# A change to a kernel

A Trainium2 kernel in raw Bass. Each change is traced through the code before it is run; then its result is given, and at the end why.

## The inputs

From the reference program:

~~~python
kernel_name = 'mk_gnn_preln_d2_gnn_r8_4cc603'
~~~

The reference program's inputs, by name, type and shape:

~~~text
x: float32 [6250, 64]
src: int32 [206250]
dst: int32 [206250]
edge_attr_16: float32 [206250, 16]
edge_weight: float32 [206250]
L0_gnn_ew1: float32 [145, 128]
L0_gnn_eb1: float32 [128]
L0_gnn_ew2: float32 [128, 128]
L0_gnn_eb2: float32 [128]
L0_gnn_nw1: float32 [192, 128]
L0_gnn_nb1: float32 [128]
L0_gnn_nw2: float32 [128, 64]
L0_gnn_nb2: float32 [64]
L1_gnn_W1: float32 [64, 128]
L1_gnn_a_src1: float32 [1, 4, 32]
L1_gnn_a_dst1: float32 [1, 4, 32]
L1_gnn_b1: float32 [128]
L1_gnn_W2: float32 [128, 64]
L1_gnn_a_src2: float32 [1, 1, 64]
L1_gnn_a_dst2: float32 [1, 1, 64]
L1_gnn_b2: float32 [64]
~~~

## The kernel

This version passes the check below. Parts that the changes do not touch are left out, as marked.

~~~python
import concourse.bass as bass
from concourse import mybir
from contextlib import ExitStack, contextmanager
F32 = mybir.dt.float32
BF16 = mybir.dt.bfloat16
I32 = mybir.dt.int32
ALU = mybir.AluOpType
ACT = mybir.ActivationFunctionType
AX = mybir.AxisListType
P = 128
N_NODES, N_EDGES = 6250, 206250
F_IN, F_HID, F_EDGE, CUTOFF = 64, 128, 16, 5.0
HEADS, CH, OUT_DIM, SLOPE = 4, 32, 64, 0.2
NT = -(-N_NODES // P)
NB = NT + 1
LANE_BITS = 7
COLS = -(-N_EDGES // P // 52) * 52
U = 4
GE = P * U
GE_BITS = 9
GROUPS = (N_EDGES + NT * (GE - 1)) // GE + 1
ROW_GROUPS = GROUPS + 12
CHUNK_BITS = 7
CHUNKS = (N_EDGES + NT * (P - 1)) // P + 1
SUPER = -(-CHUNKS // U)
ROW_CHUNKS = SUPER * U
BATCH = 26
REC = F_EDGE + 4
KX = F_EDGE + 2
ZW = F_HID + 4
BIG = float(2 ** 100)
PEEL = 8
UNROLL = 4
CODE = 16
CODE_WORDS = CODE // 2
SLOTS = 8
MAX_STEPS, LOGIT_STEPS, SLOT_STEPS = 10, 4, 6
NO_GROUP = GROUPS + 1
Z_SPARE = (NO_GROUP + 1) * GE
Z_ROWS = Z_SPARE + SLOTS * GE
N_WEIGHTS = 19
LAYERS = ((HEADS, CH), (1, OUT_DIM))
LINEAR = COLS * P
STORED = LINEAR + GE
BATCHES = [range(n, min(n + 4, NT)) for n in range(0, NT, 4)]
def part_words(heads):
    return -(-3 * heads // 2)
def row_words(heads, ch):
    return part_words(heads) + heads * (ch + 1)
class Group:
    def __init__(self, i, off, before):
        self.i, self.off, self.before = i, off, before
        self.at = off if i is None else i + off
    def slot(self, n):
        return self.off % n
    def done(self, per=1):
        n = per * (self.before + self.off + 1)
        return n if self.i is None else self.i * per + n
    def uses(self, slots, per):
        earlier = (self.before - self.slot(slots) + slots - 1) // slots
        n = per * (earlier + self.off // slots + 1)
        return n if self.i is None else self.i * (per // slots) + n
    def back(self, n):
        return Group(self.i, self.off - n, self.before)
    def exists(self):
        return self.i is not None or self.off >= 0
def pipelined(eng, items, depth, step, before=0, peel=PEEL, unroll=UNROLL, each_round=None):
    def lookup(i, t):
        def group_of(stage):
            if i is None and not 0 <= t - stage < items:
                return None
            return Group(i, t - stage, before)
        return group_of
# ... lines 74 to 82 left out
    for t in range(peel + rounds * unroll, items + depth):
        step(lookup(None, t))
def edge_pipeline(eng, items, depth, step, each_round=None):
    pipelined(eng, items, depth, step, peel=SLOTS, unroll=SLOTS, each_round=each_round)
def attention_pipeline(eng, depth, step, layer, each_round=None):
    pipelined(eng, GROUPS, depth, step, layer * GROUPS, peel=2 * SLOTS, unroll=SLOTS, each_round=each_round)
class Chain:
    def __init__(self, eng, sem):
        self.eng, self.sem, self.count, self.shift = eng, sem, 0, 0
    def __call__(self, ins):
        self.count += 1
        ins.then_inc(self.sem, 1)
        self.eng.wait_ge(self.sem, self.shift + self.count)
    @contextmanager
    def loop(self, times, per):
        first = self.count
        with self.eng.Fori(0, times) as i:
            self.shift = i * per
            yield i
        assert self.count - first == per
        self.shift, self.count = 0, first + times * per
def gnn_kernel(nc, x, ids_in, src_in, dst_next, rec_in, ew1, eb1, ew2, eb2, nw1, nb1, nw2, nb2,
               W1, a_src1, a_dst1, b1, W2, a_src2, a_dst2, b2, out):
    ctx = ExitStack()
    with ctx:
        def sb(name, shape, dt=F32):
            return ctx.enter_context(nc.sbuf_tensor(name, shape, dt))[tuple(slice(None) for _ in shape)]
        def sem(name):
            return ctx.enter_context(nc.semaphore(name))
        def dram(name, shape, dt=F32):
            return nc.dram_tensor(name, shape, dt, kind="Internal").ap()
# ... lines 114 to 136 left out
        lane_rest = sb("lane_rest", [P, 1])
        spare = sb("spare", [P, SLOTS * U])
        signs_at = sb("signs_at", [P, NB + 1])
        picks = [sb(f"pick{n}", [CODE + 3 * h, h, P], BF16) for n, (h, _) in enumerate(LAYERS)]
        lower = sb("lower", [P, P])
        ones = sb("ones", [P, P])
        ones3 = sb("ones3", [3, P], BF16)
        zero = sb("zero", [P, 1])
        w_edge = sb("w_edge", [KX, F_HID])
        w_dist = sb("w_dist", [1, F_HID])
        w_src = sb("w_src", [F_IN, F_HID])
        w_dst = sb("w_dst", [F_IN, F_HID])
        w_mid = sb("w_mid", [F_HID, F_HID])
        b_mid = sb("b_mid", [1, F_HID])
        b_rest = sb("b_rest", [1, F_HID])
        b_part = sb("b_part", [1, 3, F_HID], BF16)
        b_rows = sb("b_rows", [3, F_HID], BF16)
        w_node_h = sb("w_node_h", [F_IN, F_HID])
        w_node_a = sb("w_node_a", [F_HID, F_HID])
        w_out = sb("w_out", [F_HID, F_IN])
        nb1_col = sb("nb1_col", [F_HID, 1])
        nb2_row = sb("nb2_row", [P, F_IN])
        gat_w = [sb("gat_w1", [F_IN, F_HID]), sb("gat_w2", [F_HID, OUT_DIM])]
# ... lines 160 to 187 left out
        ARENA = 22200
        arena = sb("arena", [P, ARENA])
        def carve(start, shape, dt=F32):
            words = 1
            for n in shape:
                words *= n
            words = words if dt != BF16 else words // 2
            v = arena[:, start:start + words]
            assert start + words <= ARENA, (start, shape)
            if dt != F32:
                v = v.bitcast(dt)
            names = " ".join("abcd"[:len(shape)])
            kw = {"abcd"[n]: shape[n] for n in range(len(shape))}
            return v.rearrange(f"p ({names}) -> p {names}", **kw), start + words
        at = 0
        dst_i, at = carve(at, [COLS], I32)
        next_i, at = carve(at, [COLS], I32)
        bucket, at = carve(at, [COLS])
        hit, at = carve(at, [COLS])
        scan0, at = carve(at, [COLS])
        pos_f, at = carve(at, [COLS])
        scan1, pos_i = next_i.bitcast(F32), dst_i
        group_no, at = carve(at, [ROW_CHUNKS])
        reached, at = carve(at, [ROW_CHUNKS])
        stage, at = carve(at, [BATCH, REC])
        where, at = carve(at, [BATCH], I32)
        where2, at = carve(at, [BATCH], I32)
        place_c, at = carve(at, [BATCH], I32)
        lane_node, at = carve(at, [ROW_CHUNKS])
        blank, at = carve(at, [U, ZW])
        own_dst, at = carve(ARENA - NT * F_HID, [NT, F_HID])
        src_i = tab[:, NT * F_IN:NT * F_IN + COLS].bitcast(I32)
        key, src_hit, src_scan, place = (acc[:, k * COLS:(k + 1) * COLS] for k in range(4))
        place_i = src_hit.bitcast(I32)
        own_src = tab[:, 0:NT * F_HID].rearrange("p (t f) -> p t f", f=F_HID)
        at = 0
        xr, at = carve(at, [4, U, REC])
        rows, at = carve(at, [4, U, P], I32)
        own_hot, at = carve(at, [4, U, P])
        x_t, at = carve(at, [2, GE])
        slot_in, at = carve(at, [4, U], I32)
        slot, at = carve(at, [SLOTS, U], I32)
        lane_i, at = carve(at, [4, U], I32)
        beyond, at = carve(at, [U])
        to_spare, at = carve(at, [U])
        z_out, at = carve(at, [SLOTS, U, ZW])
        assert at <= 6 * COLS + 2 * ROW_CHUNKS
        at = 0
        z_in, at = carve(at, [SLOTS, U, ZW])
        hot, at = carve(at, [4, U, P], BF16)
        hot_f, at = carve(at, [4, U, P])
        hot_t, at = carve(at, [2, GE])
        mid_e, at = carve(at, [2, GE])
        msg, at = carve(at, [2, U, F_HID])
        own_here, at = carve(at, [4, F_HID])
        agg = acc[:, 0:NT * F_HID].rearrange("p (t f) -> p t f", f=F_HID)
        at = 0
        mid_t, at = carve(at, [2, GE])
        at = 0
        a_hot, at = carve(at, [SLOTS, U, P], BF16)
        a_hot_f, at = carve(at, [4, U, P])
        turned, at = carve(at, [SLOTS, 2, GE], BF16)
        lane_int, at = carve(at, [4, U], I32)
        lane_bits, at = carve(at, [4, U, CODE], I32)
        ids, at = carve(at, [SLOTS, 2, U], I32)
        neg_lane, at = carve(at, [4, U])
        lane_gap, at = carve(at, [2, U, P], BF16)
        logit, at = carve(at, [4, U * HEADS])
        logit2, at = carve(at, [4, U * HEADS])
        part_max, at = carve(at, [4, HEADS])
        new_max, at = carve(at, [4, HEADS])
        new_shift, at = carve(at, [4, HEADS])
        shrink, at = carve(at, [SLOTS, HEADS])
        left, at = carve(at, [4, HEADS])
        look, at = carve(at, [4, 3 * 2 * HEADS], BF16)
        g_rows, at = carve(at, [SLOTS, U * (CODE_WORDS + row_words(*LAYERS[0]))])
        g_msg, at = carve(at, [4, U * (F_HID + HEADS)])
        ps_all = ctx.enter_context(nc.psum_tensor("ps_all", [P, 8 * 512], F32))[:, :]
        ps = [ps_all[:, 512 * n:512 * (n + 1)] for n in range(8)]
        s = {}
        def S(name):
            if name not in s:
                s[name] = sem(name)
            return s[name]
        block = ctx.enter_context(nc.Block())
        class Rounds:
            def __init__(self, eng, engine, table, top, back, count):
                self.eng, self.engine, self.table, self.top, self.back, self.count = eng, engine, table, top, back, count
            def load(self, i):
                _, self.values = nc.values_load_multi_w_load_instructions(
                    self.table[0:1, bass.ds(i - self.back, self.count)], engines=(self.engine,), min_val=0, max_val=self.top,
                    skip_runtime_bounds_check_because="counts of comparisons, and starts that a minimum bounds")
            def of(self, g):
                if g.i is None:
                    return self.eng.value_load(self.table[0:1, bass.ds(g.at, 1)], min_val=0, max_val=self.top)
                return self.values[g.off + self.back]
        def four(engine, table, g, top):
            _, values = nc.values_load_multi_w_load_instructions(
                table[0:1, bass.ds(g.at * U, U)], engines=(engine,), min_val=0, max_val=top,
                skip_runtime_bounds_check_because="counts of comparisons, and starts that a minimum bounds")
            return values
        @block.sync
        def _(sp):
            sp.dma_start(xs, x.rearrange("(t p) f -> p t f", p=P)).then_inc(S("x_in"), 16)
            sp.dma_start(dst_i, ids_in[1:2, 0:LINEAR].rearrange("a (p j) -> p (a j)", p=P)).then_inc(S("dst_in"), 16)
            sp.dma_start(next_i, dst_next.rearrange("(p j) -> p j", p=P)).then_inc(S("next_in"), 16)
            sp.dma_start(src_i, src_in.rearrange("(p j) -> p j", p=P)).then_inc(S("src_in"), 16)
            loads = [
                (w_src, ew1[0:F_IN, :]), (w_dst, ew1[F_IN:2 * F_IN, :]),
                (w_edge[0:F_EDGE, :], ew1[2 * F_IN:2 * F_IN + F_EDGE, :]),
                (w_dist, ew1[2 * F_IN + F_EDGE:, :]),
                (w_edge[KX - 1:KX, :], eb1.rearrange("(a n) -> a n", a=1)),
                (w_mid, ew2), (b_mid, eb2.rearrange("(a n) -> a n", a=1)),
                (w_node_h, nw1[0:F_IN, :]), (w_node_a, nw1[F_IN:, :]), (w_out, nw2),
# ... lines 302 to 309 left out
                (att_d[1], a_dst2.rearrange("a h c -> a (h c)").broadcast_to([P, OUT_DIM])),
            ]
            assert len(loads) == N_WEIGHTS + 1
            for to, what in loads:
                sp.dma_start(to, what).then_inc(S("weights_in"), 16)
            sp.wait_ge(S("b_part_ready"), 1)
            sp.dma_start(b_rows, b_part.rearrange("a k f -> a (k f)")).then_inc(S("rows_in"), 16)
            sp.dma_start(w_edge[KX - 2:KX - 1, :], w_dist).then_inc(S("rows_in"), 16)
            sp.wait_ge(S("blanks_known"), 1)
            sp.wait_ge(S("blank_set"), 2)
            sp.dma_start(pos_d[LINEAR:, :].rearrange("(p u) w -> p (u w)", p=P), blank[:, 0, 0:U].bitcast(I32)).then_inc(S("tail_out"), 16)
            with sp.Fori(0, NB) as t:
                to = sp.value_load(blank_at[0:1, bass.ds(t, 1)], min_val=0, max_val=NO_GROUP * GE)
# ... lines 323 to 327 left out
            def load_chunks(of):
# ... lines 329 to 333 left out
                if g.back(4).exists():
# ... lines 335 to 337 left out
                    sp.sem_inc(S("sp_go"), 1)
                    sp.wait_ge(S("slot_step"), g.back(4).done(SLOT_STEPS))
                    sp.sem_inc(S("sp_go"), 1)
                for u in range(U):
                    sp.dma_start(xr[:, r, u, :], rec_d[bass.ds(firsts[u], P), :]).then_inc(S(f"rec_in{r}"), 16)
                    sp.dma_start(rows[:, r, u], ids_d[1:2, bass.ds(firsts[u], P)].broadcast_to([P, P])
                                 ).then_inc(S(f"rec_in{r}"), 16)
                    sp.dma_start(slot_in[:, r, u:u + 1], pos_d[bass.ds(firsts[u], P), :]).then_inc(S(f"rec_in{r}"), 16)
            edge_pipeline(sp, SUPER, 0, load_chunks)
            for k in range(SLOTS):
                sp.wait_ge(S(f"z_put{k}"), 16 * U * -(-(SUPER - k) // SLOTS))
            sp.wait_ge(S("z_done"), SUPER)
            sp.wait_ge(S("z_ready"), SUPER)
            sp.wait_ge(S("slot_step"), SUPER * SLOT_STEPS)
            starts = Rounds(sp, mybir.EngineType.SP, first_row, NO_GROUP * GE, 0, SLOTS)
            def load_z(of):
# ... lines 354 to 385 left out
                attention_pipeline(sp, 0, load_ids, n, firsts.load)
            sp.wait_ge(S("out_ready"), 1)
            sp.dma_start(out.rearrange("(t p) f -> p t f", p=P), hs).then_inc(S("out_done"), 16)
            sp.wait_ge(S("out_done"), 16)
        @block.gpsimd
        def _(pool):
            pool.memset(ident, 0.0).then_inc(S("const0"), 1)
            pool.memset(lower, 1.0).then_inc(S("const0"), 1)
            pool.memset(ones, 1.0).then_inc(S("const0"), 1)
            pool.memset(blank, 0.0).then_inc(S("const0"), 1)
            pool.wait_ge(S("const0"), 4)
            pool.memset(blank[:, :, F_HID:F_HID + 1], -1.0).then_inc(S("blank_set"), 2)
            pool.affine_select(out=ident, in_=ident, compare_op=ALU.not_equal, fill=1.0, base=0,
# ... lines 399 to 401 left out
            pool.iota(lanes, [[1, P]], base=0, channel_multiplier=0,
                      allow_small_or_imprecise_dtypes=True).then_inc(S("const1"), 1)
            pool.iota(group_no, [[1, ROW_CHUNKS]], base=0, channel_multiplier=0,
                      allow_small_or_imprecise_dtypes=True).then_inc(S("const1"), 1)
            pool.iota(lane_no, [[0, CODE]], base=0, channel_multiplier=1).then_inc(S("const1"), 1)
            pool.iota(lane_col, [[0, 1]], base=0, channel_multiplier=1,
                      allow_small_or_imprecise_dtypes=True).then_inc(S("const1"), 1)
            pool.iota(spare, [[P, SLOTS * U]], base=Z_SPARE, channel_multiplier=1,
                      allow_small_or_imprecise_dtypes=True).then_inc(S("const1"), 1)
            for pick in picks:
                pool.memset(pick, 0.0).then_inc(S("pick0"), 1)
            pool.wait_ge(S("pick0"), 2)
            for n, (heads, _) in enumerate(LAYERS):
                for part in range(3):
                    pool.affine_select(out=picks[n], in_=picks[n], compare_op=ALU.not_equal, fill=1.0,
                                       base=-CODE - heads * part, pattern=[[-1, heads], [0, P]],
                                       channel_multiplier=1).then_inc(S("picks_ready"), 1)
                    pool.wait_ge(S("picks_ready"), 3 * n + part + 1)
            pool.wait_ge(S("copied_d"), 32)
            pool.wait_ge(S("order_known"), 1)
# ... lines 422 to 427 left out
            with pool.Else():
                pool.wait_ge(S("base_ready"), 1)
                link = Chain(pool, S("sort_step"))
                def do(ins):
                    link(ins)
                    pool.sem_inc(S("pool_go"), 1)
# ... lines 434 to 452 left out
                with pool.Fori(0, COLS // BATCH) as i:
                    pool.dma_start(stage.rearrange("p j w -> p (j w)"), recs[:, bass.ds(i * (BATCH * REC), BATCH * REC)]
                                   ).then_inc(S("stage_in"), 16)
                    pool.tensor_copy(where, pos_i[:, bass.ds(i * BATCH, BATCH)]).then_inc(S("where_ready"), 1)
                    pool.tensor_copy(place_c, place_i[:, bass.ds(i * BATCH, BATCH)]).then_inc(S("where_ready"), 1)
                    pool.wait_ge(S("where_ready"), 3 * i + 2)
                    pool.sem_inc(S("pool_go"), 1)
# ... lines 460 to 462 left out
                    pool.sem_inc(S("pool_go"), 1)
# ... lines 464 to 476 left out
                    for part in ("put_rec", "put_src", "put_dst", "put_pos"):
                        pool.wait_ge(S(part), i * (16 * BATCH) + 16 * BATCH)
                        pool.sem_inc(S("pool_go"), 1)
                pool.sem_inc(S("ordered"), 1)
            pool.wait_ge(S("blanked"), 16 * NB)
            def put(of):
                g = of(4)
                if g is not None:
                    pool.wait_ge(S("z_ready"), g.done())
                    pool.wait_ge(S("slot_step"), g.done(SLOT_STEPS))
                    pool.sem_inc(S("pool_go"), 1)
                    for u in range(U):
                        pool.indirect_dma_start(
                            z_s, bass.IndirectOffsetOnAxis(ap=slot[:, g.slot(SLOTS), u:u + 1], axis=0),
                            z_out[:, g.slot(SLOTS), u, :], None).then_inc(S(f"z_put{g.slot(SLOTS)}"), 16)
            edge_pipeline(pool, SUPER, 4, put)
            src_buckets = Rounds(pool, mybir.EngineType.Pool, src_bucket, NT - 1, 0, SLOTS)
            def own_products(of):
                g = of(0)
                if g is None:
                    return
                b = src_buckets.of(g)
                if g.back(4).exists():
                    pool.wait_ge(S("hidden1"), g.back(4).done())
                    pool.sem_inc(S("pool_go"), 1)
                pool.tensor_copy(own_here[:, g.slot(4), :], own_src[:, bass.ds(b, 1), :].rearrange("p a f -> p (a f)")
                                 ).then_inc(S("own_here_ready"), 1)
            edge_pipeline(pool, GROUPS, 0, own_products, src_buckets.load)
            for n, (heads, ch) in enumerate(LAYERS):
                row = row_words(heads, ch)
                pool.wait_ge(S("table_out"), 16 * (n + 1))
                step = CODE_WORDS + row
                def gather_rows(of):
# ... lines 510 to 517 left out
                    pool.sem_inc(S("pool_go"), 1)
# ... lines 519 to 525 left out
        def _(act):
# ... lines 527 to 533 left out
            def own_copies(b):
                m = len(BATCHES[b]) * F_HID
                cols = slice(b * 4, b * 4 + len(BATCHES[b]))
                act.wait_ge(S("own_done"), b + 1)
                act.activation(own_dst[:, cols, :].rearrange("p t f -> p (t f)"), ps[2 + b % 2][:, 0:m], ACT.Copy).then_inc(S("own_copied"), 1)
                act.activation(own_src[:, cols, :].rearrange("p t f -> p (t f)"), ps[4][:, 0:m], ACT.Copy).then_inc(S("own_copied"), 1)
            act.wait_ge(S("bucket_ready"), 1)
            for t in range(NB + 1):
# ... lines 542 to 544 left out
            for b, tiles in enumerate(BATCHES):
                n = len(tiles) * P
                act.wait_ge(S("own_t"), b + 1)
                act.activation(tile_t[0:F_IN, b % 2, 0, 0:n], ps[b % 2][0:F_IN, 0:n], ACT.Copy).then_inc(S("own_tt"), 1)
                if b > 0:
                    own_copies(b - 1)
            own_copies(len(BATCHES) - 1)
            def bring(of):
                g = of(3)
                if g is not None:
                    act.wait_ge(S("z_done"), g.done())
                    if g.back(SLOTS).exists():
                        act.wait_ge(S(f"z_put{g.slot(SLOTS)}"), g.back(SLOTS).uses(SLOTS, 16 * U))
                    act.activation(z_out[:, g.slot(SLOTS), :, 0:F_HID], ps[2 + g.slot(2)].rearrange("p (u f) -> p u f", u=U), ACT.Copy
                                   ).then_inc(S("z_ready"), 1)
                g = of(1)
                if g is not None:
                    act.wait_ge(S("x_transposed"), g.done())
                    if g.back(2).exists():
                        act.wait_ge(S("z_done"), g.back(2).done())
                    act.activation(x_t[0:KX, g.slot(2), :], ps[g.slot(2)][0:KX, :], ACT.Copy).then_inc(S("x_t_ready"), 1)
            edge_pipeline(act, SUPER, 3, bring)
            def edge_mlp(of):
                g = of(3)
                if g is not None:
                    act.wait_ge(S("hidden2"), g.done())
                    if g.back(2).exists():
                        act.wait_ge(S("summed"), g.back(2).done())
                    act.activation(msg[:, g.slot(2)].rearrange("p u f -> p (u f)"), ps[4 + g.slot(2)], ACT.Silu
                                   ).then_inc(S("message_ready"), 1)
                g = of(2)
                if g is not None:
                    act.wait_ge(S("hidden1"), g.done())
                    if g.back(2).exists():
                        act.wait_ge(S("hidden2"), g.back(2).done())
                    act.activation(mid_e[:, g.slot(2), :], ps[2 + g.slot(2)], ACT.Silu).then_inc(S("mid_ready"), 1)
                g = of(1)
                if g is not None:
                    act.wait_ge(S("hot_turned"), g.done())
                    if g.back(2).exists():
                        act.wait_ge(S("hidden1"), g.back(2).done())
                    act.activation(hot_t[:, g.slot(2), :], ps[g.slot(2)][:, 0:GE // 2].bitcast(BF16), ACT.Copy).then_inc(S("hot_t_ready"), 1)
            edge_pipeline(act, GROUPS, 3, edge_mlp)
            for b, tiles in enumerate(BATCHES):
                n = len(tiles) * P
                act.wait_ge(S("node_t"), b + 1)
                if b > 1:
                    act.wait_ge(S("node_mid"), b - 1)
                act.activation(tile_t[0:F_IN, b % 2, 0, 0:n], ps[b % 2][0:F_IN, 0:n], ACT.Copy).then_inc(S("node_tt"), 1)
                act.activation(tile_t[:, b % 2, 1, 0:n], ps[2 + b % 2][:, 0:n], ACT.Copy).then_inc(S("node_tt"), 1)
                act.wait_ge(S("node_mid"), b + 1)
                if b > 1:
# ... lines 597 to 600 left out
            for n, (heads, ch) in enumerate(LAYERS):
# ... lines 602 to 604 left out
                for b, tiles in enumerate(BATCHES):
                    m = len(tiles) * P
                    act.wait_ge(S("gat_t"), before + b + 1)
                    if b > 1:
                        act.wait_ge(S("gat_mm"), before + b - 1)
                    act.activation(tile_t[0:k_in, b % 2, 0, 0:m], ps[b % 2][0:k_in, 0:m], ACT.Copy).then_inc(S("gat_tt"), 1)
                def attend(of):
                    g = of(5)
# ... lines 613 to 655 left out
        def _(pe):
# ... lines 657 to 686 left out
            pe.wait_ge(S("tile_groups_ready"), 1)
            pe.matmul(ps[6][0:NB, 8:11], lower[0:NB, 0:NB], tile_groups, start=True, stop=True).then_inc(S("tile_starts"), 1)
            lone = ROW_CHUNKS // 4
            pe.wait_ge(S("reached_ready"), 1)
# ... lines 691 to 704 left out
            pe.wait_ge(S("reached_ready"), 3)
            pe.matmul(ps[2][:, 0:ROW_GROUPS], ones[0:NT, :], reached[0:NT, 0:ROW_GROUPS], start=True, stop=True
                      ).then_inc(S("tables_shown"), 1)
            pe.wait_ge(S("rows_in"), 32)
            pe.wait_ge(S("chunks_ready"), 1)
            def bring(of):
                g = of(2)
                if g is not None:
                    r = g.slot(2)
                    tiles = four(mybir.EngineType.PE, chunk_tile, g, NT - 1)
                    pe.wait_ge(S("x_t_ready"), g.done())
                    pe.wait_ge(S("own_hot_ready"), g.done())
                    if g.back(2).exists():
                        pe.wait_ge(S("z_ready"), g.back(2).done())
                    for u in range(U):
                        pe.matmul(ps[2 + r][:, u * P:(u + 1) * P], x_t[0:KX, r, u * P:(u + 1) * P], w_edge, start=True, stop=False)
                        mm = pe.matmul(ps[2 + r][:, u * P:(u + 1) * P], own_hot[:, g.slot(4), u, :],
                                       own_dst[:, bass.ds(tiles[u], 1), :].rearrange("p a f -> p (a f)"), start=False, stop=True)
                    mm.then_inc(S("z_done"), 1)
                g = of(1)
                if g is not None:
                    r = g.slot(4)
                    pe.wait_ge(S(f"rec_in{r}"), g.uses(4, 16 * 3 * U))
                    if g.back(2).exists():
                        pe.wait_ge(S("x_t_ready"), g.back(2).done())
                    for u in range(U):
                        mm = pe.transpose(ps[g.slot(2)][0:KX, u * P:(u + 1) * P], xr[:, r, u, 0:KX], ident)
                    mm.then_inc(S("x_transposed"), 1)
            edge_pipeline(pe, SUPER, 2, bring)
            def edge_mlp(of):
                g = of(4)
                if g is not None:
                    r = g.slot(2)
                    pe.wait_ge(S("message_ready"), g.done())
                    if g.back(2).exists():
                        pe.wait_ge(S("added"), g.back(2).done())
                    for u in range(U):
                        mm = pe.matmul(ps[6 + r][:, 0:F_HID], hot_f[:, g.slot(4), u, :], msg[:, r, u, :],
                                       start=(u == 0), stop=(u == U - 1))
                    mm.then_inc(S("summed"), 1)
                g = of(3)
                if g is not None:
                    r = g.slot(2)
                    pe.wait_ge(S("mid_ready"), g.done())
                    if g.back(2).exists():
                        pe.wait_ge(S("message_ready"), g.back(2).done())
                    for u in range(U):
                        pe.matmul(ps[4 + r][:, u * P:(u + 1) * P], mid_e[:, r, u * P:(u + 1) * P], w_mid,
                                  start=(u == 0), stop=False, skip_group_check=True)
                    mm = pe.matmul(ps[4 + r].rearrange("p (u f) -> p u f", u=U), ones3,
                                   b_rows.unsqueeze(1).broadcast_to([3, U, F_HID]), start=False, stop=True,
                                   skip_group_check=True)
                    mm.then_inc(S("hidden2"), 1)
                g = of(2)
                if g is not None:
                    r = g.slot(2)
                    pe.wait_ge(S("own_here_ready"), g.done())
                    pe.wait_ge(S("hot_t_ready"), g.done())
                    if g.back(2).exists():
                        pe.wait_ge(S("mid_ready"), g.back(2).done())
                    pe.matmul(ps[2 + r], own_here[:, g.slot(4), :], hot_t[:, r, :],
                              start=True, stop=False, skip_group_check=True)
                    for u in range(U):
                        mm = pe.matmul(ps[2 + r][:, u * P:(u + 1) * P], z_in[:, g.slot(SLOTS), u, 0:F_HID], ident,
                                       start=False, stop=(u == U - 1), skip_group_check=True)
                    mm.then_inc(S("hidden1"), 1)
                g = of(1)
                if g is not None:
                    pe.wait_ge(S("hot_ready"), g.done(2))
                    if g.back(2).exists():
                        pe.wait_ge(S("hot_t_ready"), g.back(2).done())
                    for u in range(U):
                        mm = pe.transpose(ps[g.slot(2)][:, 0:GE // 2].bitcast(BF16)[:, u * P:(u + 1) * P], hot[:, g.slot(4), u, :], ident_b)
                    mm.then_inc(S("hot_turned"), 1)
            edge_pipeline(pe, GROUPS, 4, edge_mlp)
            pe.wait_ge(S("mlp_done"), 1)
            for b in range(len(BATCHES) + 2):
# ... lines 782 to 789 left out
                if 0 < b <= len(BATCHES):
# ... lines 791 to 795 left out
                    pe.matmul(ps[4 + c % 2][:, 0:n], w_node_h, tile_t[0:F_IN, c % 2, 0, 0:n], start=True, stop=False)
                    pe.matmul(ps[4 + c % 2][:, 0:n], w_node_a, tile_t[:, c % 2, 1, 0:n], start=False, stop=True).then_inc(S("node_mid"), 1)
                if b > 1:
                    c = b - 2
# ... lines 800 to 884 left out
        def _(dve):
# ... lines 886 to 902 left out
            layer_norm(0)
            dve.sem_inc(S("h_ready"), 1)
            dve.wait_ge(S("const1"), 7)
            link(dve.tensor_copy(ident_b, ident))
            link(dve.tensor_copy(lanes_b, lanes))
            link(dve.tensor_scalar(lane_rest, lane_col, -1.0, float(P), ALU.mult, ALU.add))
            link(dve.memset(ones3, 1.0))
            link(dve.memset(lane_code, 0.0))
            for half in range(2):
                for bit in range(LANE_BITS + 1):
                    at = half * (CODE // 2) + bit
                    link(dve.memset(bit_masks[:, at:at + 1], 1 << bit if bit < LANE_BITS else -P))
            link(dve.tensor_tensor(lane_no, lane_no, bit_masks, ALU.bitwise_and))
# ... lines 916 to 992 left out
            def fill_chunks(k, gaps):
                cols = slice(k * lone, (k + 1) * lone)
                link(dve.tensor_copy(chunk_tile[:, cols], ps[k][0:1, 0:lone]))
                link(dve.tensor_scalar(lane_node[:, cols], ps[k][:, 0:lone], float(P), lane_col, ALU.mult, ALU.add))
                link(dve.scalar_tensor_tensor(start_f[:, cols], group_no[32:33, cols], float(P), gaps[32:33, 0:lone], ALU.mult, ALU.add))
                link(dve.tensor_scalar(chunk_edge[:, cols], start_f[:, cols], float(LINEAR), None, ALU.min))
# ... lines 999 to 1030 left out
            dve.sem_inc(S("arena_free"), 1)
            def bring(of):
                g = of(0)
                if g is None:
                    return
                r = g.slot(4)
                small = S("slot_step")
                def after(k):
                    dve.wait_ge(small, g.back(1).done(SLOT_STEPS) + k)
                dve.wait_ge(S(f"rec_in{r}"), g.uses(4, 16 * 3 * U))
                src_col = xr[:, r, :, REC - 2:REC - 1].bitcast(I32).rearrange("p u a -> p (u a)")
                dst_col = xr[:, r, :, REC - 1:REC].bitcast(I32).rearrange("p u a -> p (u a)")
                if g.back(1).exists():
                    after(0)
                dve.scalar_tensor_tensor(beyond, lane_node[:, bass.ds(g.at * U, U)], lane_rest, dst_col, ALU.add, ALU.is_le
                                         ).then_inc(small, 1)
                dve.tensor_tensor(to_spare, spare[:, g.slot(SLOTS) * U:(g.slot(SLOTS) + 1) * U], slot_in[:, r], ALU.subtract).then_inc(small, 1)
                dve.tensor_scalar(lane_i[:, r], src_col, P - 1, None, ALU.bitwise_and).then_inc(small, 1)
                if g.back(4).exists():
                    dve.wait_ge(S("z_done"), g.back(4).done())
                dve.tensor_tensor(own_hot[:, r], rows[:, r],
                                  lane_node[:, bass.ds(g.at * U, U)].unsqueeze(2).broadcast_to([P, U, P]), ALU.is_equal
                                  ).then_inc(S("own_hot_ready"), 1)
                after(2)
                dve.tensor_tensor(to_spare, to_spare, beyond, ALU.mult).then_inc(small, 1)
                if g.back(SLOTS).exists():
                    dve.wait_ge(S(f"z_put{g.slot(SLOTS)}"), g.back(SLOTS).uses(SLOTS, 16 * U))
                after(3)
                dve.tensor_copy(z_out[:, g.slot(SLOTS), :, F_HID], lane_i[:, r]).then_inc(small, 1)
                after(4)
                dve.tensor_tensor(slot[:, g.slot(SLOTS)], to_spare, slot_in[:, r], ALU.add).then_inc(small, 1)
            link(dve.memset(z_out, 0.0))
            edge_pipeline(dve, SUPER, 0, bring)
            link(dve.memset(acc, 0.0))
            def edge_mlp(of):
                g = of(5)
                if g is not None:
                    b = src_buckets.of(g)
                    if g.back(1).exists():
                        dve.wait_ge(S("added"), g.back(1).done())
                    dve.wait_ge(S("summed"), g.done())
                    to = agg[:, bass.ds(b, 1), :].rearrange("p a f -> p (a f)")
                    dve.tensor_tensor(to, to, ps[6 + g.slot(2)][:, 0:F_HID], ALU.add).then_inc(S("added"), 1)
                g = of(0)
                if g is not None:
                    lane = z_in[:, g.slot(SLOTS), :, F_HID:F_HID + 1].broadcast_to([P, U, P])
                    dve.wait_ge(S(f"z_in{g.slot(SLOTS)}"), g.uses(SLOTS, 16))
                    if g.back(4).exists():
                        dve.wait_ge(S("hot_turned"), g.back(4).done())
                    dve.tensor_tensor(hot[:, g.slot(4)], lanes.unsqueeze(1).broadcast_to([P, U, P]), lane, ALU.is_equal
                                      ).then_inc(S("hot_ready"), 1)
                    if g.back(4).exists():
                        dve.wait_ge(S("summed"), g.back(4).done())
                    dve.tensor_tensor(hot_f[:, g.slot(4)], lanes.unsqueeze(1).broadcast_to([P, U, P]), lane, ALU.is_equal
                                      ).then_inc(S("hot_ready"), 1)
# ... lines 1086 to 1091 left out
            for b, tiles in enumerate(BATCHES):
                to = xs[:, tiles[0]:tiles[0] + len(tiles), :].rearrange("p t f -> p (t f)")
                dve.wait_ge(S("node_out"), b + 1)
                dve.tensor_tensor(to, to, ps[6 + b % 2][:, 0:len(tiles) * F_IN], ALU.add).then_inc(S("node_added"), 1)
            dve.wait_ge(S("node_added"), len(BATCHES))
            layer_norm(1)
# ... lines 1098 to 1179 left out
                    def after(k):
                        dve.wait_ge(small, g.back(1).done(MAX_STEPS) + k)
# ... lines 1182 to 1219 left out
                    def after(k):
                        dve.wait_ge(small, g.back(1).done(LOGIT_STEPS) + k)
# ... lines 1222 to 1239 left out
                def messages(g):
                    if g is None:
                        return
                    rows = g_rows[:, g.slot(SLOTS), 0:U * step].rearrange("p (u w) -> p u w", u=U)[:, :, CODE_WORDS:]
                    m = g_msg[:, g.slot(4), 0:U * (width + heads)].rearrange("p (u h c) -> p u h c", u=U, h=heads)
                    dve.wait_ge(S("exp_ready"), g.done())
                    dve.tensor_tensor(m[:, :, :, 0:ch], rows[:, :, at_f:row].rearrange("p u (h c) -> p u h c", h=heads),
                                      m[:, :, :, ch:ch + 1].broadcast_to([P, U, heads, ch]), ALU.mult).then_inc(S("msg_ready"), 1)
# ... lines 1248 to 1262 left out
                def attend(of):
                    codes, large, shifts = edge_codes(of(0)), largest_shares(of(3)), new_shifts(of(4))
                    logs, adds = logits(of(6)), sums(of(8))
                    for part in (shifts, codes, logs, shifts, adds, logs, shifts, codes, logs, shifts, adds, logs,
                                 large, shifts, large, shifts):
                        next(part, None)
                    messages(of(6))
                    for part in (shifts, codes, shifts):
                        next(part, None)
# ... lines 1272 to 1286 left out
_WEIGHTS = ["L0_gnn_ew1", "L0_gnn_eb1", "L0_gnn_ew2", "L0_gnn_eb2", "L0_gnn_nw1", "L0_gnn_nb1", "L0_gnn_nw2",
            "L0_gnn_nb2", "L1_gnn_W1", "L1_gnn_a_src1", "L1_gnn_a_dst1", "L1_gnn_b1", "L1_gnn_W2", "L1_gnn_a_src2",
            "L1_gnn_a_dst2", "L1_gnn_b2"]
def kernel(**inputs):
# ... lines 1291 to 1293 left out
    def padded(a, rows, fill):
        full = np.full((rows,) + a.shape[1:], fill, a.dtype)
        full[:a.shape[0]] = a
        return full
# ... lines 1298 to 1309 left out
    for name, a in named:
        arrays[f"in_{name}"] = a
        args.append(nc.dram_tensor(f"in_{name}", a.shape, mybir.dt.from_np(a.dtype), kind="ExternalInput").ap())
    args.append(nc.dram_tensor("out_0", (NT * P, F_IN), F32, kind="ExternalOutput").ap())
# ... lines 1314 to 1317 left out
~~~

## The check

Each version is built for the chip and then run in the instruction-level simulator with its race detector on. The run must end, and the outputs must be finite and agree with the reference within bounds. A version can fail by a data race, a semaphore race, a deadlock, NaN or inf, wrong values, a read of memory that it has not written, or a refusal by the build. The simulator fills memory that was never written with NaN and refuses most reads of bytes that still belong to an earlier tile.

## Change 1, to the kernel above

~~~diff
--- before.py
+++ after.py
@@ -34,7 +34,7 @@
 CODE = 16
 CODE_WORDS = CODE // 2
 SLOTS = 8
-MAX_STEPS, LOGIT_STEPS, SLOT_STEPS = 10, 4, 6
+MAX_STEPS, LOGIT_STEPS, SLOT_STEPS, OWN_STEPS = 10, 4, 6, 5
 NO_GROUP = GROUPS + 1
 Z_SPARE = (NO_GROUP + 1) * GE
 Z_ROWS = Z_SPARE + SLOTS * GE
@@ -140,9 +140,9 @@
         picks = [sb(f"pick{n}", [CODE + 3 * h, h, P], BF16) for n, (h, _) in enumerate(LAYERS)]
         lower = sb("lower", [P, P])
         ones = sb("ones", [P, P])
-        ones3 = sb("ones3", [3, P], BF16)
+        ones_b = sb("ones_b", [P, P], BF16)
         zero = sb("zero", [P, 1])
-        w_edge = sb("w_edge", [KX, F_HID])
+        w_edge = sb("w_edge", [P, F_HID])
         w_dist = sb("w_dist", [1, F_HID])
         w_src = sb("w_src", [F_IN, F_HID])
         w_dst = sb("w_dst", [F_IN, F_HID])
@@ -150,7 +150,7 @@
         b_mid = sb("b_mid", [1, F_HID])
         b_rest = sb("b_rest", [1, F_HID])
         b_part = sb("b_part", [1, 3, F_HID], BF16)
-        b_rows = sb("b_rows", [3, F_HID], BF16)
+        b_rows = sb("b_rows", [P, F_HID], BF16)
         w_node_h = sb("w_node_h", [F_IN, F_HID])
         w_node_a = sb("w_node_a", [F_HID, F_HID])
         w_out = sb("w_out", [F_HID, F_IN])
@@ -224,7 +224,7 @@
         xr, at = carve(at, [4, U, REC])
         rows, at = carve(at, [4, U, P], I32)
         own_hot, at = carve(at, [4, U, P])
-        x_t, at = carve(at, [2, GE])
+        x_t, at = carve(at, [4, GE])
         slot_in, at = carve(at, [4, U], I32)
         slot, at = carve(at, [SLOTS, U], I32)
         lane_i, at = carve(at, [4, U], I32)
@@ -236,10 +236,11 @@
         z_in, at = carve(at, [SLOTS, U, ZW])
         hot, at = carve(at, [4, U, P], BF16)
         hot_f, at = carve(at, [4, U, P])
-        hot_t, at = carve(at, [2, GE])
+        hot_t, at = carve(at, [2, GE], BF16)
         mid_e, at = carve(at, [2, GE])
         msg, at = carve(at, [2, U, F_HID])
-        own_here, at = carve(at, [4, F_HID])
+        own_here, at = carve(at, [4, 3, F_HID], BF16)
+        own_left, at = carve(at, [4, 2, F_HID])
         agg = acc[:, 0:NT * F_HID].rearrange("p (t f) -> p t f", f=F_HID)
         at = 0
         mid_t, at = carve(at, [2, GE])
@@ -292,6 +293,7 @@
             sp.dma_start(dst_i, ids_in[1:2, 0:LINEAR].rearrange("a (p j) -> p (a j)", p=P)).then_inc(S("dst_in"), 16)
             sp.dma_start(next_i, dst_next.rearrange("(p j) -> p j", p=P)).then_inc(S("next_in"), 16)
             sp.dma_start(src_i, src_in.rearrange("(p j) -> p j", p=P)).then_inc(S("src_in"), 16)
+            sp.wait_ge(S("weights_clear"), 2)
             loads = [
                 (w_src, ew1[0:F_IN, :]), (w_dst, ew1[F_IN:2 * F_IN, :]),
                 (w_edge[0:F_EDGE, :], ew1[2 * F_IN:2 * F_IN + F_EDGE, :]),
@@ -313,7 +315,7 @@
             for to, what in loads:
                 sp.dma_start(to, what).then_inc(S("weights_in"), 16)
             sp.wait_ge(S("b_part_ready"), 1)
-            sp.dma_start(b_rows, b_part.rearrange("a k f -> a (k f)")).then_inc(S("rows_in"), 16)
+            sp.dma_start(b_rows[0:3, :], b_part.rearrange("a k f -> a (k f)")).then_inc(S("rows_in"), 16)
             sp.dma_start(w_edge[KX - 2:KX - 1, :], w_dist).then_inc(S("rows_in"), 16)
             sp.wait_ge(S("blanks_known"), 1)
             sp.wait_ge(S("blank_set"), 2)
@@ -389,6 +391,8 @@
             sp.wait_ge(S("out_done"), 16)
         @block.gpsimd
         def _(pool):
+            pool.memset(w_edge, 0.0).then_inc(S("weights_clear"), 1)
+            pool.memset(b_rows, 0.0).then_inc(S("weights_clear"), 1)
             pool.memset(ident, 0.0).then_inc(S("const0"), 1)
             pool.memset(lower, 1.0).then_inc(S("const0"), 1)
             pool.memset(ones, 1.0).then_inc(S("const0"), 1)
@@ -480,7 +484,7 @@
                 pool.sem_inc(S("ordered"), 1)
             pool.wait_ge(S("blanked"), 16 * NB)
             def put(of):
-                g = of(4)
+                g = of(5)
                 if g is not None:
                     pool.wait_ge(S("z_ready"), g.done())
                     pool.wait_ge(S("slot_step"), g.done(SLOT_STEPS))
@@ -489,7 +493,9 @@
                         pool.indirect_dma_start(
                             z_s, bass.IndirectOffsetOnAxis(ap=slot[:, g.slot(SLOTS), u:u + 1], axis=0),
                             z_out[:, g.slot(SLOTS), u, :], None).then_inc(S(f"z_put{g.slot(SLOTS)}"), 16)
-            edge_pipeline(pool, SUPER, 4, put)
+            edge_pipeline(pool, SUPER, 5, put)
+            for k in range(SLOTS):
+                pool.wait_ge(S(f"z_put{k}"), 16 * U * -(-(SUPER - k) // SLOTS))
             src_buckets = Rounds(pool, mybir.EngineType.Pool, src_bucket, NT - 1, 0, SLOTS)
             def own_products(of):
                 g = of(0)
@@ -499,8 +505,16 @@
                 if g.back(4).exists():
                     pool.wait_ge(S("hidden1"), g.back(4).done())
                     pool.sem_inc(S("pool_go"), 1)
-                pool.tensor_copy(own_here[:, g.slot(4), :], own_src[:, bass.ds(b, 1), :].rearrange("p a f -> p (a f)")
-                                 ).then_inc(S("own_here_ready"), 1)
+                own = own_src[:, bass.ds(b, 1), :].rearrange("p a f -> p (a f)")
+                here, left = own_here[:, g.slot(4)], own_left[:, g.slot(4)]
+                for part, (whole, less) in enumerate(((own, left[:, 0]), (left[:, 0], left[:, 1]), (left[:, 1], None))):
+                    pool.tensor_copy(here[:, part, :], whole).then_inc(S("own_part"), 1)
+                    if less is not None:
+                        pool.wait_ge(S("own_part"), g.back(1).done(OWN_STEPS) + 2 * part + 1 if g.back(1).exists() else 2 * part + 1)
+                        pool.sem_inc(S("pool_go"), 1)
+                        pool.tensor_tensor(less, whole, here[:, part, :], ALU.subtract).then_inc(S("own_part"), 1)
+                        pool.wait_ge(S("own_part"), g.back(1).done(OWN_STEPS) + 2 * part + 2 if g.back(1).exists() else 2 * part + 2)
+                        pool.sem_inc(S("pool_go"), 1)
             edge_pipeline(pool, GROUPS, 0, own_products, src_buckets.load)
             for n, (heads, ch) in enumerate(LAYERS):
                 row = row_words(heads, ch)
@@ -550,7 +564,7 @@
                     own_copies(b - 1)
             own_copies(len(BATCHES) - 1)
             def bring(of):
-                g = of(3)
+                g = of(4)
                 if g is not None:
                     act.wait_ge(S("z_done"), g.done())
                     if g.back(SLOTS).exists():
@@ -560,10 +574,11 @@
                 g = of(1)
                 if g is not None:
                     act.wait_ge(S("x_transposed"), g.done())
-                    if g.back(2).exists():
-                        act.wait_ge(S("z_done"), g.back(2).done())
-                    act.activation(x_t[0:KX, g.slot(2), :], ps[g.slot(2)][0:KX, :], ACT.Copy).then_inc(S("x_t_ready"), 1)
-            edge_pipeline(act, SUPER, 3, bring)
+                    if g.back(4).exists():
+                        act.wait_ge(S("z_done"), g.back(4).done())
+                    act.activation(x_t[0:KX, g.slot(4), :], ps[g.slot(2)][0:KX, :], ACT.Copy).then_inc(S("x_t_ready"), 1)
+            act.wait_ge(S("x_t_clear"), 1)
+            edge_pipeline(act, SUPER, 4, bring)
             def edge_mlp(of):
                 g = of(3)
                 if g is not None:
@@ -708,7 +723,7 @@
             pe.wait_ge(S("rows_in"), 32)
             pe.wait_ge(S("chunks_ready"), 1)
             def bring(of):
-                g = of(2)
+                g = of(3)
                 if g is not None:
                     r = g.slot(2)
                     tiles = four(mybir.EngineType.PE, chunk_tile, g, NT - 1)
@@ -717,9 +732,12 @@
                     if g.back(2).exists():
                         pe.wait_ge(S("z_ready"), g.back(2).done())
                     for u in range(U):
-                        pe.matmul(ps[2 + r][:, u * P:(u + 1) * P], x_t[0:KX, r, u * P:(u + 1) * P], w_edge, start=True, stop=False)
+                        pe.matmul(ps[2 + r][:, u * P:(u + 1) * P], x_t[:, g.slot(4), u * P:(u + 1) * P], w_edge,
+                                  start=(u == 0), stop=False, skip_group_check=True)
+                    for u in range(U):
                         mm = pe.matmul(ps[2 + r][:, u * P:(u + 1) * P], own_hot[:, g.slot(4), u, :],
-                                       own_dst[:, bass.ds(tiles[u], 1), :].rearrange("p a f -> p (a f)"), start=False, stop=True)
+                                       own_dst[:, bass.ds(tiles[u], 1), :].rearrange("p a f -> p (a f)"),
+                                       start=False, stop=(u == U - 1), skip_group_check=True)
                     mm.then_inc(S("z_done"), 1)
                 g = of(1)
                 if g is not None:
@@ -730,7 +748,7 @@
                     for u in range(U):
                         mm = pe.transpose(ps[g.slot(2)][0:KX, u * P:(u + 1) * P], xr[:, r, u, 0:KX], ident)
                     mm.then_inc(S("x_transposed"), 1)
-            edge_pipeline(pe, SUPER, 2, bring)
+            edge_pipeline(pe, SUPER, 3, bring)
             def edge_mlp(of):
                 g = of(4)
                 if g is not None:
@@ -751,19 +769,20 @@
                     for u in range(U):
                         pe.matmul(ps[4 + r][:, u * P:(u + 1) * P], mid_e[:, r, u * P:(u + 1) * P], w_mid,
                                   start=(u == 0), stop=False, skip_group_check=True)
-                    mm = pe.matmul(ps[4 + r].rearrange("p (u f) -> p u f", u=U), ones3,
-                                   b_rows.unsqueeze(1).broadcast_to([3, U, F_HID]), start=False, stop=True,
+                    mm = pe.matmul(ps[4 + r].rearrange("p (u f) -> p u f", u=U), ones_b,
+                                   b_rows.unsqueeze(1).broadcast_to([P, U, F_HID]), start=False, stop=True,
                                    skip_group_check=True)
                     mm.then_inc(S("hidden2"), 1)
                 g = of(2)
                 if g is not None:
                     r = g.slot(2)
-                    pe.wait_ge(S("own_here_ready"), g.done())
+                    pe.wait_ge(S("own_part"), g.done(OWN_STEPS))
                     pe.wait_ge(S("hot_t_ready"), g.done())
                     if g.back(2).exists():
                         pe.wait_ge(S("mid_ready"), g.back(2).done())
-                    pe.matmul(ps[2 + r], own_here[:, g.slot(4), :], hot_t[:, r, :],
-                              start=True, stop=False, skip_group_check=True)
+                    for part in range(3):
+                        pe.matmul(ps[2 + r], own_here[:, g.slot(4), part, :], hot_t[:, r, :],
+                                  start=(part == 0), stop=False, skip_group_check=True)
                     for u in range(U):
                         mm = pe.matmul(ps[2 + r][:, u * P:(u + 1) * P], z_in[:, g.slot(SLOTS), u, 0:F_HID], ident,
                                        start=False, stop=(u == U - 1), skip_group_check=True)
@@ -906,7 +925,7 @@
             link(dve.tensor_copy(ident_b, ident))
             link(dve.tensor_copy(lanes_b, lanes))
             link(dve.tensor_scalar(lane_rest, lane_col, -1.0, float(P), ALU.mult, ALU.add))
-            link(dve.memset(ones3, 1.0))
+            link(dve.memset(ones_b, 1.0))
             link(dve.memset(lane_code, 0.0))
             for half in range(2):
                 for bit in range(LANE_BITS + 1):
@@ -1059,6 +1078,8 @@
                 dve.tensor_copy(z_out[:, g.slot(SLOTS), :, F_HID], lane_i[:, r]).then_inc(small, 1)
                 after(4)
                 dve.tensor_tensor(slot[:, g.slot(SLOTS)], to_spare, slot_in[:, r], ALU.add).then_inc(small, 1)
+            link(dve.memset(x_t, 0.0))
+            dve.sem_inc(S("x_t_clear"), 1)
             link(dve.memset(z_out, 0.0))
             edge_pipeline(dve, SUPER, 0, bring)
             link(dve.memset(acc, 0.0))
~~~

### Trace

1. Diff in order:
   - OWN_STEPS = 5.
   - `ones3` becomes `ones_b` [P, P] BF16. `w_edge` and `b_rows` grow to 128 partitions.
   - `x_t` gets 4 slots. `hot_t` becomes BF16. `own_here` becomes [4, 3, F_HID] BF16, and `own_left` [4, 2, F_HID] is new.
   - SP waits `weights_clear` 2 before the weight loads and loads `b_rows[0:3, :]`. Pool memsets both tensors.
   - Pool `put` moves to stage 5, followed by waits on all `z_put{k}`.
   - `own_products` splits one fp32 row tile into three BF16 parts, counting on `own_part`.
   - ACT `bring` moves to stage 4, with `x_t` slot(4) and a wait on `x_t_clear`. PE `bring` moves to stage 3 with a regrouped bank ps[2+r].
   - PE uses `ones_b`, waits `own_part`, and issues three matmuls per group. DVE memsets `ones_b` and `x_t`.

2. Are the widened weights fully written before use? Pool fills 128 partitions of `w_edge` and `b_rows`, each incrementing `weights_clear`. SP passes `sp.wait_ge(S("weights_clear"), 2)` only with both complete. The DMAs then write rows 0:16, 16:17 and 17:18 of `w_edge`, and rows 0:3 of `b_rows`. PE waits `rows_in` 32 first. Pool's memsets stand first on its queue and wait for nothing, so SP cannot stick there. Rows 18..127 and 3..127 are zero. `ones_b` is all 1.0, so the 128-row bias product equals the 3-row one. Per-partition bytes of these three tensors do not change.

3. Arena layout, phase one, in words: xr 0–320, rows to 2368, own_hot to 4416, x_t 4416–6464, slot_in 6480, slot 6512, lane_i 6528, beyond and to_spare 6536, z_out 6536–10760. COLS = 1612, SUPER = 415 and ROW_CHUNKS = 1660 give the assert limit 9672 + 3320 = 12992, which holds. lane_node is at 13590–15250, blank ends at 15778, and own_dst starts at 15928, so none is touched.

4. Phase two: z_in 0–4224, hot to 5248, hot_f to 7296, hot_t to 7808, mid_e to 8832, msg to 9856, own_here 9856–10624, own_left 10624–11648. Can Pool's first `own_here` write meet a z_out still being read? The old `own_here` began at 10368 while the old z_out ended at 9736. The two now overlap in 9856–10760. The added loop waits `16 * U * -(-(SUPER - k) // SLOTS)` on every `z_put{k}`: k = 0..6 gives 52 puts (3328) and k = 7 gives 51 (3264). All DMA reads have then landed. Each put had waited `z_ready` and all SLOT_STEPS, which covers ACT's and DVE's writes of z_out. The DMA page of the Trainium skill says only the full count means complete, and that is the count waited for.

5. own_left also lies over group_no (9672–11332) and the head of reached (11332–12992). DVE's printed reads of group_no are chained by `link` before its `bring`, and PE's read of reached precedes its `bring`. Pool writes only after z_done → z_ready → z_put. The new z_out tail lies over group_no, and DVE clears it after its own chained reads. Lines 999 to 1030 are left out, so other early readers cannot be excluded. The old z_out already reached 64 words into group_no.

6. x_t clearing: DVE runs `link(dve.memset(x_t, 0.0))`, waits for it, then `sem_inc(x_t_clear)`. ACT waits for 1 before writing rows 0:18 of a slot. PE reads all 128 rows after `x_t_ready`, so it is ordered behind both writers. No NaN meets the zero weight rows. The memset spans the end of bucket and nearly all of hit; ACT's work on bucket feeds the counts that DVE consumes, though the joining lines are left out.

7. Does the deeper `bring` pipeline deadlock? At t = 9 PE does group 6 (needs x_t_ready 7, own_hot_ready 7, z_ready of group 4), then transposes group 8 (needs x_t_ready of group 6). ACT at t = 8 did group 4's z_out; at t = 7 it copied group 6. DVE at t = 9 needs z_done of group 5, made by PE at t = 8. ACT at t = 9 does group 5's z_out, then x_t for group 8, needing z_done of group 4, made at t = 7. Pool at t = 9 puts group 4. DVE at group 8 needs z_put of group 0, made at Pool t = 5. No cycle forms. The first groups have no back dependency, and the tail t = 415..419 drains by depth. Depth 5 fits the peel of 8.

8. Slots: x_t group 4 reuses slot 0 after z_done of group 0. The x_t slot is 4-wide on both ACT and PE; the PSUM bank stays slot(2). own_hot reuse waits z_done of g−4, so the PE delay is covered.

9. Bank ps[2+r] in `bring`: u = 0 starts, u = 1..3 do not. The PSUM page says first_mm clears bits over the whole bank in the written quadrants, and a matmul with the bit clear overwrites. Output covers all four quadrants, so u = 1..3 overwrite cleanly, and the own_hot products then add. The previous reader is closed by `z_ready` of g−2.

10. own_part, group 0: copy (1), wait 1, subtract (2), wait 2, copy (3), wait 3, subtract (4), wait 4, copy (5). Group 1: copy makes 6, wait 5+1 = 6. The last copy of group 0 and the first of group 1 may both be in flight, but 6 needs both. Group 451 ends at 2260. PE waits 5, 10, …, so all parts of g are complete. Could own_left be overwritten while read? Slot 0 returns at group 4, long after waits at 6 and above proved count 5. own_here reuse keeps `hidden1` of g−4.

11. Values: the three BF16 parts hold fp32's 24 bits with exact remainders, and the one-hot `hot_t` holds 0 or 1. Both matmul operands are BF16; remainders stay fp32. `start=(part == 0)` clears once, two parts add, then z_in through ident adds. All Pool operands are in SBUF, which GpSimd may access.

12. Phase three: g_rows 9328–14000 covers own_here and own_left. Gathers start after `table_out`, downstream of every hidden1. gather_rows is left out, but the wait before it is printed.

13. Weighing: nothing found fails. The riskiest new access is Pool's write of own_here over z_out, closed by the added `z_put{k}` loop. Residual risk is in the left-out lines, such as another use of `ones3` or an early arena reader. A pass is expected.

Verdict before the run: it passes the check (chance of passing: 83 in 100).

### Result

The version passed the check. It also gave the right result on a Trainium2 chip.

## Why change 1 passed

A near version failed with a data race:

~~~text
RaceCondition: Single-core race (core 0)
WRITE(arena) without proper synchronization with prior op READ(arena) that updates z_put6 to 3296, but this WRITE only waited on z_put6 >= 3264. The prior op is SDMA packets on SWDGE queue 0 (qPoolDynamic) engines 0,1,2,3,4,5,6,7,8,9,10,11,12,13,14,15 (#1658 on engine 0).
Prior Instruction I-3847 :  PL DMACopy out=[dt.float32@z_s_set:[[132, 236544], [1, 132]]] in=[dt.float32@arena_set+9836:[[22200, 128], [1, 132]], dt.int32@arena_set+6505:[[22200, 128], [1, 1]], R[Pool_last_index_3845]] queue=qPoolDynamic mode=Copy oob_is_err=True cce_op=AluOpType.bypass single_packet=False ant_dge_precooked=False  update:S[z_put6]+=16
[cut]
~~~

From that version to this one:

~~~diff
--- before.py
+++ after.py
@@ -495,4 +495,6 @@
                             z_out[:, g.slot(SLOTS), u, :], None).then_inc(S(f"z_put{g.slot(SLOTS)}"), 16)
             edge_pipeline(pool, SUPER, 5, put)
+            for k in range(SLOTS):
+                pool.wait_ge(S(f"z_put{k}"), 16 * U * -(-(SUPER - k) // SLOTS))
             src_buckets = Rounds(pool, mybir.EngineType.Pool, src_bucket, NT - 1, 0, SLOTS)
             def own_products(of):
~~~

The risky access is Pool's first write of `own_here`. With `x_t` at 4 slots, `z_out` fills arena words 6536 to 10760. `own_here` now starts at 9856; in the parent it started at 10368 while `z_out` ended at 9736, so that disjoint layout protected the parent.

The near version lacked only `for k in range(SLOTS): pool.wait_ge(S(f"z_put{k}"), ...)`. Its message has I-3847 reading from word 9836, which is 6536 + 25 × 132: slot 6, u = 1, words 9836 to 9968. It raises `z_put6` to 3296 = 51 × 64 + 32, the second put of that slot's last use, while the WRITE had waited only for 3264, the end of the use before. The printed part of the message names no writer. The wait that removes the race stands on Pool's queue, and the first Pool write that meets these words is the `tensor_copy` into part 0 of `own_here` slot 0 (9856 to 9920). The readers of `z_in` stand behind SP's own full `z_put` waits, but Pool's copy needs no `z_in`.

The added loop makes Pool wait for 52 × 64 = 3328 on slots 0 to 6 and 51 × 64 = 3264 on slot 7. The deciding rule is the Trainium skill's DMA page: completion shows only at the full semaphore count, and queue order does not give it. The message agrees. The version also gave the right result on the chip; no chip run of the near version is shown.

The trace in hindsight. The forecast was right, and step 4 decided it: the `z_put` totals 3328 and 3264 recount correctly. Its overlap of 9856 to 10760 is too wide for `own_here` alone, which ends at 10624; the words from 10624 to 10760 are met by `own_left`, which the same Pool waits cover. Step 6 is false where it says the memset covers "nearly all of hit". `hit` is 4836 to 6448 and `x_t` is 4416 to 6464, so all of `hit` and 16 words of `scan0` are cleared. Steps 5, 6 and 12 leaned partly on left-out lines, for early arena readers and the order up to the gathers; the passing run shows no race there.

To carry over. When a change grows or moves buffers carved from one arena, recompute both phases' ranges. For each new overlap, check that the new writer's engine itself is ordered, directly or through another engine, behind the earlier reads and writes of those words; for DMA reads, a wait for the full count of the last ones shows it.
